# A change to a kernel

A Trainium2 kernel in raw Bass. Each change is traced through the code before it is run; then its result is given, and at the end why.

## The inputs

From the reference program:

~~~python
kernel_name = 'mk_vit_tower_d2_tok_img1024_r4_d17c4e'
~~~

The reference program's inputs, by name, type and shape:

~~~text
x: float32 [16, 3, 96, 96]
L0_tok_W: float32 [256, 768]
L0_tok_b: float32 [256]
L0_tok_cls_token: float32 [1, 1, 256]
L0_tok_pos_embed: float32 [1, 37, 256]
L0_attn_W_kv: float32 [256, 64]
L0_attn_g_kv: float32 [64]
L0_attn_W_kdec: float32 [64, 256]
L0_attn_W_vdec: float32 [64, 256]
L0_attn_W_q: float32 [256, 128]
L0_attn_W_qdec: float32 [128, 256]
L0_attn_W_krope: float32 [256, 512]
L0_attn_W_qrope: float32 [128, 512]
L0_attn_W_o: float32 [256, 256]
L0_ffn_shared_up: float32 [1, 256, 1024]
L0_ffn_shared_down: float32 [1, 1024, 256]
L0_ffn_routed_up: float32 [8, 256, 1024]
L0_ffn_routed_down: float32 [8, 1024, 256]
L0_ffn_router_w: float32 [256, 8]
L1_attn_w_in: float32 [256, 256]
L1_attn_w_x: float32 [256, 96]
L1_attn_w_dt: float32 [64, 256]
L1_attn_b_dt: float32 [256]
L1_attn_A_log: float32 [256, 16]
L1_attn_Dp: float32 [256]
L1_ffn_gate_weight: float32 [64, 256]
L1_ffn_e_bias: float32 [64]
L1_ffn_w1: float32 [64, 128, 256]
L1_ffn_w2: float32 [64, 256, 128]
L1_ffn_w3: float32 [64, 128, 256]
L1_ffn_shared_gate: float32 [256, 256]
L1_ffn_shared_up: float32 [256, 256]
L1_ffn_shared_down: float32 [256, 256]
~~~

## The kernel

This version passes the check below. Parts that the changes do not touch are left out, as marked.

~~~python
from contextlib import ExitStack
import numpy as np
import concourse.bass as bass
from concourse import mybir
F32 = mybir.dt.float32
BF16 = mybir.dt.bfloat16
ALU = mybir.AluOpType
ACT = mybir.ActivationFunctionType
AX = mybir.AxisListType
P = 128
B = 16
T = 37
NT = B * T
NTILE = -(-NT // P)
ROWS = [min(P, NT - P * t) for t in range(NTILE)]
NPAD = NTILE * P
HALF = NT // 2
D = 256
KP = 768 // P
LN_EPS = 1e-5
RMS_EPS = 1e-6
NH, HD, RD = 16, 16, 32
R_KV, R_Q = 64, 128
# ... lines 24 to 26 left out
GROUPS = [(g * GR, min(GR, NT - g * GR)) for g in range(-(-NT // GR))]
NG = len(GROUPS)
# ... lines 29 to 46 left out
NS = 16
R_DT = 64
# ... lines 49 to 68 left out
def vit_tower(nc, A, out):
    ctx = ExitStack()
    with ctx:
# ... lines 72 to 75 left out
        PS = ctx.enter_context(nc.psum_tensor("PS", [P, 8, 512], F32))
        h = sb("h", [P, NTILE, D])
        xn = sb("xn", [P, NTILE, D])
        xT = sb("xT", [P, 2, NPAD])
        stats = sb("stats", [P, NTILE, 6])
        mv = sb("mv", [P, NTILE, 2])
        std = sb("std", [P, NTILE])
        rstd = sb("rstd", [P, NTILE])
# ... lines 84 to 88 left out
        before = sb("before", [P, 8, 8])
# ... lines 90 to 97 left out
        w_x = sb("w_x", [P, 2, R_DT + 2 * NS])
        w_dt = sb("w_dt", [R_DT, D])
        b_dt = sb("b_dt", [P, 2])
        w_inT = sb("w_inT", [P, 2, D])
        sel_f = sb("sel_f", [NS, 2, P])
        BC = 48
        dtlow_w = sb("dtlow_w", [R_DT, D])
        dt_w = sb("dt_w", [P, 2, D])
        bc_w = sb("bc_w", [P, 2, BC])
# ... lines 107 to 148 left out
        ssq = sb("ssq", [P, NTILE])
        rms = sb("rms", [P, NTILE])
# ... lines 151 to 153 left out
        (hT0, xe, xeT, yT, ysb, yg, hTi) = views((P, (FT0, NT)), (HS, (SLOTS0, 2 * D)), (P, (SLOTS0, 2, TS)), (P, (2, TS)),
                                            (HS, (SLOTS0, 2 * D)), (P, (K0, NTILE, D)),
                                                 (P, (FT0, SLOTS0 * TS)))
# ... lines 157 to 176 left out
        gate_k = sb("gate_k", [P, K0, NTILE])
# ... lines 178 to 245 left out
        scan_in = sem("scan_in")
# ... lines 247 to 249 left out
        var_ready = sem("var_ready")
        std_ready = sem("std_ready")
        xn_ready = sem("xn_ready")
        xT_mm = sem("xT_mm")
        xT_lo = sem("xT_lo")
        xT_hi = sem("xT_hi")
# ... lines 256 to 269 left out
        dve_zeroed = sem("dve_zeroed")
# ... lines 271 to 274 left out
        yg_in = [[sem(f"yg_in{k}_{t}") for t in range(NTILE)] for k in range(K0)]
# ... lines 276 to 281 left out
        dtw_mm, dtw_ready = sem("dtw_mm"), sem("dtw_ready")
# ... lines 283 to 313 left out
            else:
                eng.wait_ge(hc_ready, sum(k not in BY_POOL for k in range(n + 1)))
        def out_bank(x, grp):
# ... lines 317 to 322 stand in the diff
        ROWS_IN = 16 * NTILE
        @block.sync
        def _(sp):
# ... lines 326 to 343 left out
            for dst, name in ((w_in[:, :, :], "w_in"), (w_x[:, :, :], "w_x"), (w_dt[:, :], "w_dt"),
                              (b_dt[:, :], "b_dt"), (a_log[:, :, :], "a_log"), (d_p[:, :], "d_p"),
                              (sel[:, :, :], "sel"), (w_inT[:, :, :], "w_inT"), (sel_f[:, :, :], "sel_f")):
                sp.dma_start(dst, A[name]).then_inc(scan_in, 16)
# ... lines 348 to 360 left out
            for t in range(NTILE):
                sp.wait_ge(xn_ready, NTILE + t + 1)
                sp.dma_start(xrow[t * P:t * P + ROWS[t], :], xn[0:ROWS[t], t, :]).then_inc(xg_in, 16)
# ... lines 364 to 389 left out
            for t in range(NTILE):
                sp.wait_ge(xn_ready, 3 * NTILE + t + 1)
                sp.dma_start(xg[t * P:t * P + ROWS[t], 0:D], xn[0:ROWS[t], t, :]).then_inc(xg_in, 16)
# ... lines 393 to 413 left out
            sp.dma_start(xg[4 * P:NT, D:XGW], gates1[0:ROWS[4], 4, :]).then_inc(xg_in, 16)
# ... lines 415 to 426 left out
            for t in range(NTILE):
                if t == 0:
                    sp.wait_ge(acc_added, 3)
# ... lines 430 to 436 stand in the diff
        @block.gpsimd
        def _(pool):
            nc.gpsimd.memset(vpad[:, :, :, :], 0.0).then_inc(pool_zeroed, 1)
            nc.gpsimd.memset(zeros[:, :], 0.0).then_inc(pool_zeroed, 1)
            for k in range(7):
# ... lines 442 to 444 left out
                nc.gpsimd.tensor_tensor(qk[:, u % 2, m, 0, :], r[:, 0, :], r[:, 1, :], ALU.subtract)
                nc.gpsimd.tensor_tensor(qk[:, u % 2, m, 1, :], r[:, 2, :], r[:, 3, :], ALU.add).then_inc(rope_done, 1)
            for u in range(2 * NG):
# ... lines 448 to 450 left out
                nc.gpsimd.tensor_tensor(prob[0:rows, u % PROBS, :, 0:rows], prob[0:rows, u % PROBS, :, 0:rows],
                                        rsum[0:rows, g % 2, 8 * x:8 * x + 8].unsqueeze(2).broadcast_to([rows, 8, rows]),
                                        ALU.mult).then_inc(p_ready, 1)
# ... lines 454 to 462 left out
            for t in range(NTILE):
                for k in range(K0):
                    nc.gpsimd.indirect_dma_start(
                        rows_by_expert, bass.IndirectOffsetOnAxis(ap=slots[0:ROWS[t], k, t:t + 1], axis=0),
                        xn[0:ROWS[t], t, :], None).then_inc(sorted_out, 16)
# ... lines 468 to 480 left out
            def fetch(k):
                for t in range(NTILE):
                    nc.gpsimd.indirect_dma_start(
                        yg[0:ROWS[t], k, t, :], None, rows_by_expert,
                        bass.IndirectOffsetOnAxis(ap=slots[0:ROWS[t], k, t:t + 1], axis=0)).then_inc(yg_in[k][t], 16)
# ... lines 486 to 500 left out
            nc.gpsimd.tensor_tensor(rest[32:32 + NS, :], cT, c3[0:NS, :], ALU.subtract).then_inc(c_rest, 1)
            pool.wait_ge(c_part, 2)
            nc.gpsimd.tensor_tensor(rest[64:64 + NS, :], rest[32:32 + NS, :], c3[32:32 + NS, :], ALU.subtract).then_inc(c_rest, 1)
            pool.wait_ge(inp_part, 1)
            pool.wait_ge(c_rest, 2)
            nc.gpsimd.tensor_tensor(rest[32:32 + NS, :], inpT, inp3[0:NS, :], ALU.subtract).then_inc(inp_rest, 1)
            pool.wait_ge(c_part, 3)
            pool.wait_ge(inp_part, 2)
            nc.gpsimd.tensor_tensor(rest[64:64 + NS, :], rest[32:32 + NS, :], inp3[32:32 + NS, :], ALU.subtract).then_inc(inp_rest, 1)
            pool.wait_ge(inp_rest, 2)
            for n in range(NS):
                pool.wait_ge(cb_ready, n + 1)
                if n in BY_POOL:
                    pool.wait_ge(scanned, 2 * n + 1)
                    pool.wait_ge(hc_used, n - 2)
                    nc.gpsimd.tensor_tensor(hc[:, n % 3, :], hs[:, n % 2, 0, :], cb_sb[:, n % 2, :],
                                            ALU.mult).then_inc(hcg_ready, 1)
# ... lines 518 to 523 left out
                nc.gpsimd.tensor_tensor(hc[:, 3 + n % 3, :], hs[:, n % 2, 1, :], cb_sb[:, n % 2, :],
                                        ALU.mult).then_inc(hcp_ready, 1)
# ... lines 526 to 555 left out
            for q in range(2):
# ... lines 557 to 559 left out
                pool.dma_start(acc_sb[0:ROWS[4], q, 4, :], acc[q][4 * P:NT, :]).then_inc(acc_in, 16)
# ... lines 561 to 563 left out
        def _(act):
            steps = [0]
            def link(ins):
                steps[0] += 1
# ... lines 568 to 577 stand in the diff
                nc.scalar.activation(kvsq[:, t, :], PS[:, KV_BANK[t], 0:R_KV], ACT.Square,
                                     accum_out=ssq[:, t:t + 1]).then_inc(sq_rms_ready, 1)
            act.wait_ge(sq_rms_ready, NTILE)
            nc.scalar.activation(rms[:, :], ssq[:, :], ACT.Sqrt, bias=RMS_EPS, scale=1.0 / R_KV).then_inc(sq_rms_ready, 1)
            act.wait_ge(rrms_qc_ready, 1)
            for t in range(NTILE):
                nc.scalar.activation(kvrow[:, t, :], PS[:, KV_BANK[t], 0:R_KV], ACT.Copy,
                                     scale=rrms[:, t:t + 1]).then_inc(kvrow_kvn_ready, 1)
            act.wait_ge(kvq_mm, NTILE + 2)
            nc.scalar.activation(kvn, PS[0:R_KV, 4:6, :].rearrange("p b n -> p (b n)")[:, 0:NT], ACT.Copy,
                                 scale=g_kv[:, 0:1]).then_inc(kvrow_kvn_ready, 1)
            act.wait_ge(pool_zeroed, 1)
            def v_of(i, g0, n, rows):
                src = PS[0:rows, 4 + i, (g0 % 2) * D:(g0 % 2 + n) * D].rearrange("p (g q r j d) -> p r (g q) j d", g=n, q=2, r=2, j=4)
                dst = vpad[0:rows, g0:g0 + n].rearrange("p g (q r j) c -> p r (g q) j c", q=2, r=2, j=4)
                for r in range(2):
                    last = nc.scalar.copy(dst[:, r, :, :, HD * r:HD * (r + 1)], src[:, r])
                return last
            def keep_v(i):
                act.wait_ge(v_mm, i + 1)
                if i < NG // 2 - 1:
# ... lines 599 to 603 left out
            def exps_of_heads(g):
# ... lines 605 to 608 left out
                for j in range(2):
                    act.wait_ge(max_ready, 2 * g + j + 1)
                    for i in range(4 * j, 4 * j + 4):
                        last = nc.scalar.activation(prob[0:rows, (2 * g) % PROBS, i, 0:rows],
                                                    PS[0:rows, j, (i % 4) * GR:(i % 4) * GR + rows], ACT.Exp,
                                                    bias=mx[0:rows, i:i + 1],
# ... lines 615 to 621 left out
            def keep_transposed(u):
# ... lines 623 to 626 left out
                for q in range(2):
                    k = 2 * u + q
                    act.wait_ge(pt_mm, k + 1)
                    nc.scalar.copy(probT[0:rows, u % 4, 4 * q:4 * q + 4, 0:rows],
                                   PS[0:rows, 4 + k % 2, 0:4 * GR].rearrange("p (c n) -> p c n", c=4)[:, :, 0:rows]).then_inc(pt_ready, 1)
            def keep_output(g):
                c0, rows = GROUPS[g]
                act.wait_ge(pv_mm, g + 1)
                nc.scalar.copy(OT[:, :, c0:c0 + rows],
                               PS[:, 7, 0:2 * GR].rearrange("p (m n) -> p m n", m=2)[:, :, 0:rows]).then_inc(o_ready, 1)
            for g in range(NG):
# ... lines 638 to 640 left out
                    keep_v(2)
                if g >= 2:
                    keep_output(g - 2)
# ... lines 644 to 649 stand in the diff
            keep_output(NG - 1)
            layernorm(1)
            act.wait_ge(route0_step, 1)
# ... lines 653 to 666 left out
                                             PS[:, z, 0:2 * width].rearrange("p (f n) -> p f n", f=2), ACT.Gelu).then_inc(gelu_done, 1)
            with act.Fori(0, big) as i:
                gelus(i, TS)
# ... lines 670 to 685 stand in the diff
            for c in range(2):
                act.wait_ge(dt_mm, c + 1)
                nc.scalar.activation(spa[:, c, :].rearrange("p (b n) -> p b n", b=2), PS[:, 4 + 2 * c:6 + 2 * c, 0:HALF], ACT.Abs,
                                     bias=b_dt[:, c:c + 1]).then_inc(sp_abs, 1)
            for c in range(2):
                act.wait_ge(sp_abs, c + 1)
                nc.scalar.activation(spa[:, c, :], spa[:, c, :], ACT.Exp, scale=-1.0).then_inc(spexp_ready, 1)
            act.wait_ge(spexp_ready, 2)
            for c in range(2):
                nc.scalar.activation(spa[:, c, :], spa[:, c, :], ACT.Ln, bias=1.0).then_inc(sp_ln, 1)
            act.wait_ge(bc_mm, 1)
            nc.scalar.copy(bT.rearrange("p (b n) -> p b n", b=2), PS[0:NS, 4:6, 0:HALF]).then_inc(b_ready, 1)
            nc.scalar.copy(cT.rearrange("p (b n) -> p b n", b=2), PS[32:32 + NS, 4:6, 0:HALF]).then_inc(c_ready, 1)
            act.wait_ge(c_ready, 1)
            nc.scalar.copy(c3[0:NS, :], cT).then_inc(c_part, 1)
            act.wait_ge(a_ready, 1)
            act.wait_ge(ring_ready, 1)
            for n in range(NS):
                for c in range(2):
# ... lines 705 to 709 left out
                    nc.scalar.activation(barA[:, k % BA, :].rearrange("p (b t) -> p b t", b=B)[:, :, 1:T],
                                         dt[:, c, :].rearrange("p (b t) -> p b t", b=B)[:, :, 1:T], ACT.Exp,
                                         scale=a_neg[:, c, n:n + 1]).then_inc(barA_ready, 1)
                if n == 0:
                    act.wait_ge(c_rest, 1)
                    nc.scalar.copy(c3[32:32 + NS, :], rest[32:32 + NS, :]).then_inc(c_part, 1)
                    act.wait_ge(inp_ready, 1)
                    nc.scalar.copy(inp3[0:NS, :], inpT).then_inc(inp_part, 1)
                    act.wait_ge(c_rest, 2)
                    nc.scalar.copy(c3[64:64 + NS, :], rest[64:64 + NS, :]).then_inc(c_part, 1)
                if n == 1:
                    act.wait_ge(inp_rest, 1)
                    nc.scalar.copy(inp3[32:32 + NS, :], rest[32:32 + NS, :]).then_inc(inp_part, 1)
# ... lines 723 to 726 left out
                nc.scalar.copy(cb_sb[:, n % 2, :], PS[:, 5:7, :].rearrange("p b n -> p (b n)")[:, 0:NT]).then_inc(cb_ready, 1)
                if n == 1:
                    act.wait_ge(inp_rest, 2)
                    nc.scalar.copy(inp3[64:64 + NS, :], rest[64:64 + NS, :]).then_inc(inp_part, 1)
            layernorm(3)
# ... lines 732 to 738 left out
            def keep_items(hh, q):
                act.wait_ge(t_mm, hh * 2 + (q + 1))
                nc.scalar.copy(xeT1[:, q, :], PS[:, 6 + q, 0:2 * MC]).then_inc(xeT1_ready, 1)
# ... lines 742 to 747 left out
            with act.Fori(0, mixed) as i:
                for s in range(2):
# ... lines 750 to 757 left out
                    for q in range(2):
                        act.wait_ge(sy_mm, hh * 2 + (GROUP + q + 1))
                        act.wait_ge(acc_done[q], hh * 16 + 16 * ZEROED)
                        nc.scalar.activation(ysp[:, q, :], PS[:, 6 + q, 0:D], ACT.Copy,
                                             scale=gate_cur[:, q:q + 1]).then_inc(ysp_ready, 1)
# ... lines 763 to 766 left out
        def _(dve):
            steps = [0]
            def step(ins):
                steps[0] += 1
                ins.then_inc(dve_step, 1)
            def settle():
                dve.wait_ge(dve_step, steps[0])
# ... lines 774 to 793 stand in the diff
                step(nc.vector.tensor_tensor(cmp_gt[:, :, :, :], sj, se, ALU.is_gt))
                link(nc.vector.tensor_tensor(cmp_eq[:, :, :, :], sj, se, ALU.is_equal))
                link(nc.vector.tensor_tensor(cmp_eq[:, :, :, :].rearrange("p t e j -> p t (e j)"),
                                             cmp_eq[:, :, :, :].rearrange("p t e j -> p t (e j)"),
                                             before[:, :, :].rearrange("p e j -> p (e j)").unsqueeze(1).broadcast_to([P, NTILE, 64]),
                                             ALU.mult))
                link(nc.vector.tensor_tensor(cmp_gt[:, :, :, :], cmp_gt[:, :, :, :], cmp_eq[:, :, :, :], ALU.add))
                link(nc.vector.tensor_reduce(rank[:, :, :], cmp_gt[:, :, :, :], AX.X, ALU.add))
            nc.vector.memset(zerosb[:, :], 0.0).then_inc(dve_zeroed, 1)
            nc.vector.memset(bc_w[:, :, :], 0.0).then_inc(dve_zeroed, 1)
            step(nc.vector.memset(inp3[:, :], 0.0))
            step(nc.vector.memset(c3[:, :], 0.0))
            link(nc.vector.memset(h[:, NTILE - 1, :], 0.0))
            dve.wait_ge(pos_in, 48)
# ... lines 808 to 818 stand in the diff
            settle()
            nc.vector.reciprocal(rrms[:, :], rms[:, :]).then_inc(rrms_qc_ready, 1)
            dve.wait_ge(kvq_mm, NTILE + 1)
# ... lines 822 to 824 left out
            def rope_product(k, j, bank, tab):
                return nc.vector.tensor_tensor(
                    rope_buffer(k)[:, j, :].rearrange("p (n b t) -> p n b t", n=2, t=T),
                    PS[:, bank:bank + 2, 0:HALF].rearrange("p n (b t) -> p n b t", t=T),
                    (ropet if k % 4 >= 2 else ropeq)[:, tab, :].unsqueeze(1).unsqueeze(1).broadcast_to([P, 2, 8, T]), ALU.mult)
# ... lines 830 to 848 left out
            nc.vector.tensor_tensor(qk[:, 1, 3, 0, :], r[:, 0, :], r[:, 1, :], ALU.subtract)
# ... lines 850 to 866 left out
            def invert_sums(u):
# ... lines 868 to 875 left out
                nc.vector.reciprocal(rs, rs).then_inc(sums_ready, 1)
            def add_attention(t):
                dve.wait_ge(wo_mm, t + 1)
                nc.vector.tensor_tensor(h[0:ROWS[t], t, :], PS[0:ROWS[t], WO_BANK[t], 0:D], h[0:ROWS[t], t, :],
# ... lines 880 to 894 stand in the diff
                return v[:, :].unsqueeze(2).broadcast_to([P, NTILE, n])
            link(nc.vector.tensor_reduce(r5[:, :], logits, AX.X, ALU.max))
            nc.vector.tensor_tensor(lg0[:, :, :], logits, over_e(r5), ALU.subtract).then_inc(route0_step, 1)
            dve.wait_ge(r0_exp, 1)
            link(nc.vector.tensor_reduce(r5[:, :], lg0[:, :, :], AX.X, ALU.add))
            link(nc.vector.reciprocal(r5[:, :], r5[:, :]))
            link(nc.vector.tensor_tensor(p0[:, :, :], lg0[:, :, :], over_e(r5), ALU.mult))
            dve.wait_ge(route_in, 10 * 16)
            rank_of(p0[:, :, :])
            nc.vector.scalar_tensor_tensor(chosen0b[:, :, :], rank[:, :, :], float(K0), over_e(validb), ALU.is_lt,
                                           ALU.mult).then_inc(route0_step, 1)
            for tiles in EARLY:
                a, b = tiles[0], tiles[-1] + 1
                nc.vector.tensor_tensor(h[:, a:b, :], h[:, a:b, :], xn[:, a:b, :], ALU.add).then_inc(y_taken, 1)
            step(nc.vector.tensor_tensor(h[:, LATE[0]:NTILE, :], h[:, LATE[0]:NTILE, :], xn[:, LATE[0]:NTILE, :], ALU.add))
# ... lines 910 to 918 left out
            link(nc.vector.tensor_tensor(nitems2[:, :, :], sized[:, :, :],
                                         nitems[:, :].unsqueeze(1).broadcast_to([P, 2, 8]), ALU.mult))
            flat_upto = upto_items[:, :, :].rearrange("p s e -> p (s e)")
            flat_items = nitems2[:, :, :].rearrange("p s e -> p (s e)")
            link(nc.vector.tensor_tensor_scan(flat_upto, ones16[:, :], flat_items, 0.0, ALU.mult, ALU.add))
            link(nc.vector.tensor_tensor(first_slot[:, :, :], upto_items[:, :, :], nitems2[:, :, :], ALU.subtract))
# ... lines 925 to 927 left out
            link(nc.vector.tensor_scalar(first_row[:, :, :], first_slot[:, :, :], float(TS), 1.0, ALU.mult, ALU.add))
            step(nc.vector.tensor_reduce(counts[:, 0:2], place2[:, :, :], AX.X, ALU.add))
            link(nc.vector.tensor_tensor(first_row[:, :, :], first_row[:, :, :], sized[:, :, :], ALU.mult))
# ... lines 931 to 933 left out
            link(nc.vector.tensor_tensor(slot_of[:, :, :], slot_of[:, :, :], chosen0b[:, :, :], ALU.mult))
            for t in range(NTILE):
                step(nc.vector.max(slots8[:, t, :], slot_of[:, t, :]))
            settle()
# ... lines 938 to 940 left out
            for s in range(SLOTS0):
                step(nc.vector.scalar_tensor_tensor(in_reach[:, s, :, :], two, float(TS * (s + 1)), two, ALU.is_le, ALU.mult))
# ... lines 943 to 979 left out
            link(nc.vector.scalar_tensor_tensor(last_first[:, :], flat_items[0:1, :], 0.0,
                                                     first_slot[0:1, :, :].rearrange("p s e -> p (s e)"), ALU.is_gt, ALU.mult))
# ... lines 982 to 986 left out
            for k in range(K0):
                link(nc.vector.tensor_tensor(rank[:, :, :], slot_of[:, :, :],
                                             slots8[:, :, k:k + 1].broadcast_to([P, NTILE, 8]), ALU.is_equal))
                link(nc.vector.tensor_tensor(rank[:, :, :], rank[:, :, :], p0[:, :, :], ALU.mult))
                link(nc.vector.tensor_reduce(gate_k[:, k, :], rank[:, :, :], AX.X, ALU.add))
# ... lines 992 to 999 left out
            for grp, tiles in enumerate(EARLY):
                dve.wait_ge(y_mm, grp + 1)
                for t in tiles:
                    last = nc.vector.tensor_tensor(h[0:ROWS[t], t, :], PS[0:ROWS[t], 4 + grp, (t % 2) * D:(t % 2 + 1) * D],
                                                   h[0:ROWS[t], t, :], ALU.add)
                last.then_inc(y_taken, 1)
            def keep_sums(i, width):
                for s in range(SLOTS0):
# ... lines 1008 to 1014 left out
                    for j, n in enumerate(PART[width]):
# ... lines 1016 to 1021 left out
            dve.wait_ge(y_taken, 2 * NE)
            def add_late(t):
# ... lines 1024 to 1041 stand in the diff
            for c in range(2):
                dve.wait_ge(sp_abs, c + 1)
                nc.vector.tensor_scalar(spb[:, c, :].rearrange("p (b n) -> p b n", b=2), PS[:, 4 + 2 * c:6 + 2 * c, 0:HALF],
                                        b_dt[:, c:c + 1], 0.0, ALU.add, ALU.max).then_inc(sp_taken, 1)
            dve.wait_ge(sp_taken, 2)
            nc.vector.tensor_scalar(spb, spb, DT_MAX - DT_MIN, DT_MIN, ALU.mult, ALU.add).then_inc(sp_max, 1)
# ... lines 1048 to 1051 left out
            for c in range(2):
                dve.wait_ge(sp_ln, c + 1)
                nc.vector.scalar_tensor_tensor(dt[:, c, :], spa[:, c, :], DT_MAX - DT_MIN, spb[:, c, :], ALU.mult,
# ... lines 1055 to 1057 left out
                nc.vector.tensor_tensor(dtu[:, c, :], dt[:, c, :], u[:, c, :], ALU.mult).then_inc(dtu_ready, 1)
            for c in range(2):
                last = nc.vector.tensor_scalar(du[:, c, :], u[:, c, :], d_p[:, c:c + 1], None, ALU.mult)
# ... lines 1061 to 1063 left out
            nc.vector.tensor_tensor(inpT.rearrange("p (b n) -> p b n", b=2), PS[0:NS, 6:8, 0:HALF],
                                    bT.rearrange("p (b n) -> p b n", b=2), ALU.mult).then_inc(inp_ready, 1)
            IB = PS[:, 3:5, :].rearrange("p b n -> p (b n)")[:, 0:NT]
            for n in range(NS):
                dve.wait_ge(ib_mm, n + 1)
                for c in range(2):
# ... lines 1070 to 1075 left out
                    nc.vector.tensor_tensor_scan(hs[:, n % 2, c, :], barA[:, k % BA, :], IB, 0.0, ALU.mult, ALU.add).then_inc(scanned, 1)
                if n not in BY_POOL:
                    dve.wait_ge(cb_ready, n + 1)
                    dve.wait_ge(scanned, 2 * n + 1)
# ... lines 1080 to 1091 stand in the diff
                    nc.vector.tensor_tensor(hT1[:, slot, n * HALF:(n + 1) * HALF], silu_g[:, n, :], PS[:, 2 * n + 1, 0:HALF],
                                            ALU.mult).then_inc(hT_ready, 1)
            def add_output(x, gate, grps=(0, 1, 2)):
                for grp in grps:
# ... lines 1096 to 1098 left out
                    for t in tiles:
                        y = PS[0:ROWS[t], out_bank(x, grp), (t % 2) * D:(t % 2 + 1) * D]
                        if gate is None:
                            last = nc.vector.tensor_tensor(h[0:ROWS[t], t, :], y, h[0:ROWS[t], t, :], ALU.add)
                        else:
                            last = nc.vector.scalar_tensor_tensor(h[0:ROWS[t], t, :], y, gate(t), h[0:ROWS[t], t, :],
                                                                  ALU.mult, ALU.add)
# ... lines 1106 to 1115 left out
            settle()
# ... lines 1117 to 1120 left out
            link(nc.vector.tensor_tensor(tmp[:, :, :].rearrange("p t (g e) -> p (t g) e", g=NGRP),
                                         sfc[:, :, :].rearrange("p t (g e) -> p (t g) e", g=NGRP),
                                         gscore[:, :, :].rearrange("p t g -> p (t g)").unsqueeze(2).broadcast_to([P, NTILE * NGRP, 8]),
                                         ALU.mult))
            for t in range(NTILE):
                step(nc.vector.max(top8[:, t, :], tmp[:, t, :]))
            settle()
            for t in range(NTILE):
                step(nc.vector.match_replace(tmp[:, t, :], top8[:, t, :], tmp[:, t, :], REMOVED))
            settle()
            link(nc.vector.tensor_scalar(chosen[:, :, :], tmp[:, :, :], REMOVED, None, ALU.is_equal))
            nc.vector.tensor_copy(chosenb[:, :, :], chosen[:, :, :]).then_inc(choice_ready, 1)
            step(nc.vector.tensor_tensor(scores[:, :, :], scores[:, :, :], chosen[:, :, :], ALU.mult))
# ... lines 1134 to 1137 left out
            link(nc.vector.tensor_tensor(active[:, 1:2], active[:, 1:2], active[:, 0:1], ALU.subtract))
# ... lines 1139 to 1142 left out
            nc.vector.tensor_scalar(onehot[:, ND1:NLIST], place[:, :], upto_n[:, 1:2], active[:, 1:2], ALU.is_equal,
                                    ALU.mult).then_inc(route1_step, 1)
# ... lines 1145 to 1168 left out
            nc.vector.scalar_tensor_tensor(gates1[:, :, 1:NR1 + 1], earlier, float(CAP), scores[:, :, :],
                                           ALU.is_lt, ALU.mult).then_inc(choice_ready, 1)
# ... lines 1171 to 1209 left out
            with dve.Fori(0, mixed) as i:
                for s in range(2):
# ... lines 1212 to 1223 left out
                    for q in range(2):
# ... lines 1225 to 1227 left out
                        nc.vector.tensor_tensor(hTs[:, q, :], sgs[:, q, :], PS[:, 6 + q, 3 * MC:4 * MC], ALU.mult).then_inc(hTs_ready, 1)
# ... lines 1229 to 1239 left out
            for q in range(2):
                dve.wait_ge(acc_in, 64)
                nc.vector.tensor_tensor(h[:, 0:4, :], h[:, 0:4, :], acc_sb[:, q, 0:4, :], ALU.add).then_inc(acc_added, 1)
                nc.vector.tensor_tensor(h[0:ROWS[4], 4, :], h[0:ROWS[4], 4, :], acc_sb[0:ROWS[4], q, 4, :], ALU.add).then_inc(acc_added, 1)
# ... lines 1244 to 1246 left out
        def _(pe):
            mm = nc.tensor.matmul
            def keep_busy(bank, n):
                for _ in range(n):
                    mm(PS[:, bank, :], zerosb[:, 0:P], zerosb[:, :], start=True, stop=True)
            def transpose_xn(l, fill=0):
                for t in range(NTILE):
                    pe.wait_ge(xn_ready, NTILE * l + t + 1)
# ... lines 1255 to 1264 stand in the diff
            keep_busy(7, 7)
            def embed(k, t):
                return mm(PS[0:ROWS[t], t, 0:D], patches[:, k, t * P:t * P + ROWS[t]], wtok[:, k, :], start=k == 0, stop=k == KP - 1)
# ... lines 1268 to 1275 left out
                embed(KP - 1, t).then_inc(embed_mm, 1)
            pe.wait_ge(pos_in, 48)
            keep_busy(7, 16)
# ... lines 1279 to 1284 stand in the diff
            for n in range(2):
                for c in range(2):
                    last = mm(PS[:, 2 + n, 0:HALF], wq[:, c, :], xT[:, c, half(n)], start=c == 0, stop=c == 1)
            last.then_inc(kvq_mm, 1)
            for t in range(NTILE):
                pe.wait_ge(kvrow_kvn_ready, t + 1)
                last = nc.tensor.transpose(PS[0:R_KV, 4 + t // 4, (t % 4) * P:(t % 4 + 1) * P], kvrow[:, t, :], ident[:, :])
# ... lines 1292 to 1294 left out
            for u in range(4):
                p = u // 2
                for part in range(3):
# ... lines 1298 to 1303 left out
                    for n in range(2):
                        if u % 2 == 0:
                            last = mm(PS[:, bank + n, 0:HALF], wqa[:, m, :] if part else wqb[:, p, :], qc[:, half(n)], start=True, stop=True)
                        else:
                            for c in range(2):
                                last = mm(PS[:, bank + n, 0:HALF], wkar[:, c, m, :] if part else wkbr[:, c, p, :], xT[:, c, half(n)],
# ... lines 1310 to 1376 left out
            def project_out(t):
# ... lines 1378 to 1380 left out
                        pe.wait_ge(h_attn, t)
                else:
                    pe.wait_ge(exp_ready, 3 * NG - 1)
# ... lines 1384 to 1393 stand in the diff
                    project_out(2)
                if g == 0:
                    pe.wait_ge(v_ready, 3)
                transpose_p(2 * g)
# ... lines 1398 to 1405 stand in the diff
            times_v(NG - 1)
            project_out(4)
            keep_busy(7, 10)
# ... lines 1409 to 1414 stand in the diff
            def rows_of_slots(s):
                pe.wait_ge(route0_step, 3 + s)
                for j in range(2):
# ... lines 1418 to 1423 left out
            for f in range(FT0):
# ... lines 1425 to 1427 left out
                for n in range(2):
                    for c in range(2):
                        last = mm(PS[:, 2 * z + n, 0:HALF], w0up[:, SHARED, c, f * P:(f + 1) * P], xT[:, c, half(n)],
# ... lines 1431 to 1444 left out
            for grp, tiles in enumerate(EARLY):
                pe.wait_ge(y_taken, grp + 1)
                for t in tiles:
                    for f in range(FT0):
                        if t == 0:
                            pe.wait_ge(gelu_done, f + 1)
                        last = mm(PS[0:ROWS[t], 4 + grp, (t % 2) * D:(t % 2 + 1) * D],
                                  hT0[:, f, t * P:t * P + ROWS[t]], w0dn[:, SHARED, f, :], start=f == 0, stop=f == FT0 - 1)
                last.then_inc(y_mm, 1)
            def transpose_item(s, width):
                for j, n in enumerate(PART[width]):
# ... lines 1456 to 1464 left out
            def item_pair(i, width):
                for s in range(SLOTS0):
# ... lines 1467 to 1485 left out
                    for c in range(2):
                        pe.wait_ge(yT_ready, i * (SLOTS0 * 2) + (2 * s + c + 1))
                        for j, n in enumerate(PART[width]):
# ... lines 1489 to 1496 left out
            for t in LATE:
                for f in range(FT0):
# ... lines 1499 to 1517 stand in the diff
            pe.wait_ge(dtw_ready, 3)
# ... lines 1519 to 1524 stand in the diff
                last.then_inc(dt_mm, 1)
            for c in range(2):
                for n in range(2):
                    for k in range(2):
                        last = mm(PS[:, 2 * c + n, 0:HALF], w_in[:, k, c * P:(c + 1) * P], xT[:, k, half(n)], start=k == 0, stop=k == 1)
                last.then_inc(u_mm, 1)
            pe.wait_ge(sp_taken, 1)
            for n in range(2):
                for k in range(2):
                    last = mm(PS[0:BC, 4 + n, 0:HALF], bc_w[:, k, :], xT[:, k, half(n)], start=k == 0, stop=k == 1)
# ... lines 1535 to 1537 left out
            for k in range(2):
                pe.wait_ge(dtu_ready, k + 1)
                for n in range(2):
                    last = mm(PS[0:NS, 6 + n, 0:HALF], a_neg[:, k, :], dtu[:, k, half(n)], start=k == 0, stop=k == 1)
# ... lines 1542 to 1545 left out
            def add_to_y(src, c):
                for t in range(NTILE):
                    last = mm(PS[0:ROWS[t], t // 2, (t % 2) * D + c * P:(t % 2) * D + (c + 1) * P],
                              src[:, t * P:t * P + ROWS[t]], ident[:, :], start=False, stop=False, skip_group_check=True)
# ... lines 1550 to 1559 left out
            for n in range(NS):
# ... lines 1561 to 1581 left out
            add_products(NS - 2)
            add_products(NS - 1)
            for bank in range(3):
                last = mm(PS[:, bank, :], zerosb[:, 0:P], zerosb[:, :], start=False, stop=True, skip_group_check=True)
            last.then_inc(yscan_mm, 1)
# ... lines 1587 to 1592 stand in the diff
            def expert_up(s, halves=(0, 1)):
                for n in halves:
                    for j in range(2):
                        for c in range(2):
                            w = (2 * j + c) * F1
                            last = mm(PS[:, 2 * n + j, 0:HALF], w1s[:, s, w:w + F1], xT[:, c, half(n)], start=c == 0, stop=c == 1)
                    last.then_inc(gu_mm, 1)
            def expert_down(s, x, grps=(0, 1, 2)):
                for grp in grps:
# ... lines 1602 to 1604 left out
                    for t in tiles:
                        last = mm(PS[0:ROWS[t], out_bank(x, grp), (t % 2) * D:(t % 2 + 1) * D],
                                  hT1[:, s, t * P:t * P + ROWS[t]], w1s[:, s, 4 * F1:4 * F1 + D], start=True, stop=True)
# ... lines 1608 to 1726 left out
    before = np.broadcast_to(np.tril(np.ones((8, 8), f), -1), (P, 8, 8))
# ... lines 1728 to 1759 left out
    I = {k: np.asarray(v) for k, v in inputs.items()}
# ... lines 1761 to 1813 left out
~~~

## The check

Each version is built for the chip and then run in the instruction-level simulator with its race detector on. The run must end, and the outputs must be finite and agree with the reference within bounds. A version can fail by a data race, a semaphore race, a deadlock, NaN or inf, wrong values, a read of memory that it has not written, or a refusal by the build. The simulator fills memory that was never written with NaN and refuses most reads of bytes that still belong to an earlier tile. The race detector takes semaphore waits and drains, with what follows from them, as order. Queue order serves between TensorE's matmuls and transposes, except in the row-tile case below; on another engine it does not order a compute instruction's write after an earlier compute instruction's read, whatever the distance. It also counts as data races, when nothing orders them, two engines on one PSUM bank and 32-partition quadrant, reads included; two matmuls from different row tiles of one tiling mode into one bank and quadrant; and two Pool instructions in which different Q7 cores both read or both write the same 16 partitions, the cores being counted from each operand's start partition. A wait on an engine's compute instruction covers its earlier compute instructions. Most reads of SBUF or PSUM bytes last written under another tensor's name are refused, padding included.

## Change 1, to the kernel above

~~~diff
--- before.py
+++ after.py
@@ -317,6 +317,7 @@
             return 6 if grp == 2 and isinstance(x, int) and x < 2 else (4, 5, 4)[grp]
         def first_half(i, s):
             return i * 2 + s
+        LN_PARTS = ((0, 4), (4, NTILE))
         EARLY = [(0, 1)]
         LATE = [2, 3, 4]
         NE = len(EARLY)
@@ -430,7 +431,7 @@
                 sp.wait_ge(y1_taken, total * (3 * SLOTS1) + (12 + t // 2 + 1))
                 sp.dma_start(out[t * P:t * P + ROWS[t], :], h[0:ROWS[t], t, :]).then_inc(out_done, 16)
             sp.wait_ge(out_done, 16 * NTILE)
-        KV_BANK = (0, 1, 6, 7, 5)
+        KV_BANK = (0, 6, 7, 5, 1)
         WO_BANK = (6, 6, 6, 0, 1)
         def rope_buffer(k):
             return rt_c if k % 3 == 2 else rt[:, k % 3]
@@ -568,10 +569,12 @@
                 ins.then_inc(act_step, 1)
                 act.wait_ge(act_step, steps[0])
             def layernorm(l):
-                act.wait_ge(var_ready, l + 1)
-                nc.scalar.activation(std[:, :], mv[:, :, 1], ACT.Sqrt, bias=LN_EPS).then_inc(std_ready, 1)
-                act.wait_ge(xT_mm, l + 1)
-                nc.scalar.copy(xT[:, 1, :], PS[:, 2:4, :].rearrange("p b n -> p (b n)")[:, 0:NPAD]).then_inc(xT_hi, 1)
+                for p, (a, b) in enumerate(LN_PARTS):
+                    act.wait_ge(var_ready, 2 * l + p + 1)
+                    nc.scalar.activation(std[:, a:b], mv[:, a:b, 1], ACT.Sqrt, bias=LN_EPS).then_inc(std_ready, 1)
+                for p, (a, b) in enumerate(LN_PARTS):
+                    act.wait_ge(xT_mm, 2 * l + p + 1)
+                    nc.scalar.copy(xT[:, 1, a * P:b * P], PS[:, 2 + p, 0:(b - a) * P]).then_inc(xT_hi, 1)
             layernorm(0)
             for t in range(NTILE):
                 act.wait_ge(kvq_mm, t + 1)
@@ -644,6 +647,8 @@
                 if g:
                     keep_transposed(2 * g - 1)
                 exps(2 * g + 1)
+                if g == NG - 1:
+                    nc.scalar.activation(rms[:, :], ssq[:, :], ACT.Sqrt, bias=RMS_EPS, scale=1.0 / R_KV)
                 keep_transposed(2 * g)
             keep_output(NG - 2)
             keep_transposed(2 * NG - 1)
@@ -670,16 +675,6 @@
             with act.Fori(big, iters0) as i:
                 gelus(i, TSS)
             nc.scalar.activation(rms[:, :], ssq[:, :], ACT.Sqrt, bias=RMS_EPS, scale=1.0 / R_KV)
-            act.wait_ge(dtw_mm, 1)
-            nc.scalar.copy(dtlow_w[:, :], PS[0:R_DT, 4, 0:D]).then_inc(dtw_ready, 1)
-            act.wait_ge(dtw_mm, 2)
-            act.wait_ge(dve_zeroed, 2)
-            for w in range(2):
-                last = nc.scalar.copy(bc_w[:, :, 32 * w:32 * w + NS],
-                                      PS[:, 5, 0:4 * NS].rearrange("p (k w n) -> p k w n", k=2, w=2)[:, :, w, :])
-            last.then_inc(dtw_ready, 1)
-            act.wait_ge(dtw_mm, 3)
-            nc.scalar.copy(dt_w[:, :, :].rearrange("p k n -> p (k n)"), PS[:, 3, :]).then_inc(dtw_ready, 1)
             layernorm(2)
             act.wait_ge(scan_in, 9 * 16)
             nc.scalar.activation(a_neg[:, :, :], a_log[:, :, :], ACT.Exp).then_inc(a_exp, 1)
@@ -774,20 +769,23 @@
             def link(ins):
                 step(ins)
                 settle()
-            def layernorm(l, with_stats=False):
-                for t in range(0 if with_stats else NTILE):
-                    step(nc.vector.bn_stats(stats[:, t, :], h[:, t, :]))
+            def layernorm(l, last_tile):
                 settle()
-                for t in range(NTILE):
+                for t in range(*LN_PARTS[0]):
                     last = nc.vector.bn_aggr(mv[:, t, :], stats[:, t, :])
                 last.then_inc(var_ready, 1)
-                dve.wait_ge(std_ready, l + 1)
-                link(nc.vector.reciprocal(rstd[:, :], std[:, :]))
-                for t in range(NTILE):
-                    nc.vector.tensor_scalar(xn[:, t, :], h[:, t, :], mv[:, t, 0:1], rstd[:, t:t + 1],
-                                            ALU.subtract, ALU.mult).then_inc(xn_ready, 1)
-                dve.wait_ge(xT_mm, l + 1)
-                nc.vector.tensor_copy(xT[:, 0, :], PS[:, 0:2, :].rearrange("p b n -> p (b n)")[:, 0:NPAD]).then_inc(xT_lo, 1)
+                last_tile()
+                settle()
+                nc.vector.bn_aggr(mv[:, NTILE - 1, :], stats[:, NTILE - 1, :]).then_inc(var_ready, 1)
+                for p, (a, b) in enumerate(LN_PARTS):
+                    dve.wait_ge(std_ready, 2 * l + p + 1)
+                    link(nc.vector.reciprocal(rstd[:, a:b], std[:, a:b]))
+                    for t in range(a, b):
+                        nc.vector.tensor_scalar(xn[:, t, :], h[:, t, :], mv[:, t, 0:1], rstd[:, t:t + 1],
+                                                ALU.subtract, ALU.mult).then_inc(xn_ready, 1)
+                for p, (a, b) in enumerate(LN_PARTS):
+                    dve.wait_ge(xT_mm, 2 * l + p + 1)
+                    nc.vector.tensor_copy(xT[:, 0, a * P:b * P], PS[:, p, 0:(b - a) * P]).then_inc(xT_lo, 1)
             def rank_of(score):
                 sj = score.unsqueeze(2).broadcast_to([P, NTILE, 8, 8])
                 se = score.unsqueeze(3).broadcast_to([P, NTILE, 8, 8])
@@ -808,11 +806,13 @@
             for t in range(NTILE):
                 step(nc.vector.tensor_tensor(h[0:ROWS[t], t, :], pos_rows[0:ROWS[t], t, :], cls_rows[0:ROWS[t], t, :], ALU.add))
             settle()
-            for t in range(NTILE):
+            def add_embedding(t):
                 dve.wait_ge(embed_mm, t + 1)
                 link(nc.vector.tensor_tensor(h[0:ROWS[t], t, :], PS[0:ROWS[t], t, 0:D], h[0:ROWS[t], t, :], ALU.add))
                 step(nc.vector.bn_stats(stats[:, t, :], h[:, t, :]))
-            layernorm(0, with_stats=True)
+            for t in range(NTILE - 1):
+                add_embedding(t)
+            layernorm(0, lambda: add_embedding(NTILE - 1))
             step(nc.vector.memset(mx[:, :], 0.0))
             step(nc.vector.memset(rsum[:, :, :], 0.0))
             dve.wait_ge(sq_rms_ready, NTILE + 1)
@@ -880,15 +880,30 @@
                                         ALU.add).then_inc(h_attn, 1)
                 dve.wait_ge(h_attn, t + 1)
                 step(nc.vector.bn_stats(stats[:, t, :], h[:, t, :]))
+            def keep_scan_weights(g):
+                if g == 0:
+                    dve.wait_ge(dtw_mm, 1)
+                    nc.vector.tensor_copy(dtlow_w[:, :], PS[0:R_DT, 7, 0:D]).then_inc(dtw_ready, 1)
+                if g == 1:
+                    dve.wait_ge(dtw_mm, 2)
+                    dve.wait_ge(dve_zeroed, 2)
+                    for w in range(2):
+                        last = nc.vector.tensor_copy(bc_w[:, :, 32 * w:32 * w + NS],
+                                                     PS[:, 6, 0:4 * NS].rearrange("p (k w n) -> p k w n", k=2, w=2)[:, :, w, :])
+                    last.then_inc(dtw_ready, 1)
+                if g == 2:
+                    dve.wait_ge(dtw_mm, 3)
+                    nc.vector.tensor_copy(dt_w[:, :, :].rearrange("p k n -> p (k n)"), PS[:, 6, :]).then_inc(dtw_ready, 1)
             for g in range(NG):
                 shift_scores(g)
+                keep_scan_weights(g)
                 invert_sums(2 * g)
                 if g >= 4:
                     add_attention(g - 4)
                 invert_sums(2 * g + 1)
-            for t in range(NG - 4, NTILE):
+            for t in range(NG - 4, NTILE - 1):
                 add_attention(t)
-            layernorm(1, with_stats=True)
+            layernorm(1, lambda: add_attention(NTILE - 1))
             dve.wait_ge(route0_mm, 1)
             logits = PS[:, 7, 0:NTILE * 8].rearrange("p (t e) -> p t e", t=NTILE)
             def over_e(v, n=8):
@@ -1024,18 +1039,21 @@
                 dve.wait_ge(late_mm, t - LATE[0] + 1)
                 step(nc.vector.tensor_tensor(h[0:ROWS[t], t, :], PS[0:ROWS[t], t - LATE[0], 0:D], h[0:ROWS[t], t, :], ALU.add))
                 settle()
-            for k in (1, 0):
-                for t in range(NTILE):
-                    if k == 0 and t < len(LATE):
-                        add_late(LATE[t])
-                    dve.wait_ge(yg_in[k][t], 16)
-                    step(nc.vector.scalar_tensor_tensor(h[0:ROWS[t], t, :], yg[0:ROWS[t], k, t, :],
-                                                        gate_k[0:ROWS[t], k, t:t + 1], h[0:ROWS[t], t, :],
-                                                        ALU.mult, ALU.add))
-                    settle()
-                    if k == 0:
-                        step(nc.vector.bn_stats(stats[:, t, :], h[:, t, :]))
-            layernorm(2, with_stats=True)
+            def add_routed(k, t):
+                dve.wait_ge(yg_in[k][t], 16)
+                link(nc.vector.scalar_tensor_tensor(h[0:ROWS[t], t, :], yg[0:ROWS[t], k, t, :],
+                                                    gate_k[0:ROWS[t], k, t:t + 1], h[0:ROWS[t], t, :],
+                                                    ALU.mult, ALU.add))
+            def close_tile(t):
+                if t in LATE:
+                    add_late(t)
+                add_routed(0, t)
+                step(nc.vector.bn_stats(stats[:, t, :], h[:, t, :]))
+            for t in range(NTILE):
+                add_routed(1, t)
+            for t in range(NTILE - 1):
+                close_tile(t)
+            layernorm(2, lambda: close_tile(NTILE - 1))
             dve.wait_ge(a_exp, 1)
             nc.vector.tensor_scalar(a_neg[:, :, :], a_neg[:, :, :], -1.0, None, ALU.mult).then_inc(a_ready, 1)
             nc.vector.memset(barA.rearrange("p r (b t) -> p r b t", b=B)[:, :, :, 0:1], 0.0).then_inc(ring_ready, 1)
@@ -1080,12 +1098,14 @@
                     if n >= 3:
                         dve.wait_ge(hc_used, n - 2)
                     nc.vector.tensor_tensor(hc[:, n % 3, :], hs[:, n % 2, 0, :], cb_sb[:, n % 2, :], ALU.mult).then_inc(hc_ready, 1)
+            def add_scan(t):
+                link(nc.vector.tensor_tensor(h[0:ROWS[t], t, :], PS[0:ROWS[t], t // 2, (t % 2) * D:(t % 2 + 1) * D],
+                                             h[0:ROWS[t], t, :], ALU.add))
+                step(nc.vector.bn_stats(stats[:, t, :], h[:, t, :]))
             dve.wait_ge(yscan_mm, 1)
-            for t in range(NTILE):
-                step(nc.vector.tensor_tensor(h[0:ROWS[t], t, :], PS[0:ROWS[t], t // 2, (t % 2) * D:(t % 2 + 1) * D],
-                                             h[0:ROWS[t], t, :], ALU.add))
-            settle()
-            layernorm(3)
+            for t in range(NTILE - 1):
+                add_scan(t)
+            layernorm(3, lambda: add_scan(NTILE - 1))
             def hidden(x, slot, halves=(0, 1)):
                 for n in halves:
                     dve.wait_ge(silu_ready, x * 2 + (n + 1))
@@ -1255,10 +1275,12 @@
                     for c in range(2):
                         last = nc.tensor.transpose(PS[:, 2 * c + t // 4, (t % 4) * P:(t % 4 + 1) * P],
                                                    xn[:, t, c * P:(c + 1) * P], ident[:, :])
-                last.then_inc(xT_mm, 1)
+                    if t in (NTILE - 2, NTILE - 1):
+                        last.then_inc(xT_mm, 1)
                 keep_busy(7, fill)
-                pe.wait_ge(xT_lo, l + 1)
-                pe.wait_ge(xT_hi, l + 1)
+            def need_xT(l, p):
+                pe.wait_ge(xT_lo, 2 * l + p + 1)
+                pe.wait_ge(xT_hi, 2 * l + p + 1)
             def half(n):
                 return slice(n * HALF, (n + 1) * HALF)
             pe.wait_ge(dve_zeroed, 1)
@@ -1279,6 +1301,8 @@
             transpose_xn(0, 4)
             pe.wait_ge(attn_in, 9 * 16)
             for t in range(NTILE):
+                if t in (0, NTILE - 1):
+                    need_xT(0, t // (NTILE - 1))
                 for c in range(2):
                     last = mm(PS[:, KV_BANK[t], 0:R_KV], xT[:, c, t * P:(t + 1) * P], wkv[:, c, :], start=c == 0, stop=c == 1)
                 last.then_inc(kvq_mm, 1)
@@ -1384,10 +1408,30 @@
                 for m in range(2):
                     last = mm(PS[0:ROWS[t], WO_BANK[t], 0:D], OT[:, m, t * P:t * P + ROWS[t]], wo[:, m, :], start=m == 0, stop=m == 1)
                 last.then_inc(wo_mm, 1)
+            def scan_low_weights():
+                for e in range(2):
+                    last = mm(PS[0:R_DT, 7, 0:D], w_x[:, e, 0:R_DT], w_inT[:, e, :], start=e == 0, stop=e == 1)
+                last.then_inc(dtw_mm, 1)
+            def scan_bc_weights():
+                for k in range(2):
+                    for e in range(2):
+                        last = mm(PS[:, 6, k * 2 * NS:(k + 1) * 2 * NS], w_inT[:, e, k * P:(k + 1) * P], w_x[:, e, R_DT:R_DT + 2 * NS],
+                                  start=e == 0, stop=e == 1)
+                last.then_inc(dtw_mm, 1)
+            def scan_dt_weights():
+                pe.wait_ge(dtw_ready, 2)
+                for k in range(2):
+                    last = mm(PS[:, 6, k * D:(k + 1) * D], dtlow_w[:, k * P:(k + 1) * P], w_dt[:, :], start=True, stop=True)
+                last.then_inc(dtw_mm, 1)
             keep_busy(7, 4)
+            pe.wait_ge(scan_in, 9 * 16)
+            scan_low_weights()
             for g in range(NG):
-                if g < 4:
-                    keep_busy(6 if g else 7, (4, 6, 5, 4)[g])
+                if g == 1:
+                    pe.wait_ge(dtw_ready, 1)
+                    keep_busy(7, 6)
+                if g == 2:
+                    scan_dt_weights()
                 if g + 1 < NG:
                     next_scores(g + 1)
                 else:
@@ -1398,8 +1442,11 @@
                 if g:
                     times_v(g - 1)
                 else:
-                    keep_busy(6, 7)
+                    scan_bc_weights()
+                    keep_busy(6, 2)
                 transpose_p(2 * g + 1)
+                if g == 2:
+                    pe.wait_ge(dtw_ready, 3)
                 if g in (3, 4):
                     project_out(g - 3)
             project_out(3)
@@ -1409,6 +1456,8 @@
             transpose_xn(1, 5)
             pe.wait_ge(route_in, 10 * 16)
             for t in range(NTILE):
+                if t in (0, NTILE - 1):
+                    need_xT(1, t // (NTILE - 1))
                 for c in range(2):
                     last = mm(PS[:, 7, 8 * t:8 * t + 8], xT[:, c, t * P:(t + 1) * P], rw0[:, c, :], start=c == 0, stop=c == 1)
             last.then_inc(route0_mm, 1)
@@ -1499,19 +1548,6 @@
                     last = mm(PS[0:ROWS[t], t - LATE[0], 0:D], hT0[:, f, t * P:t * P + ROWS[t]], w0dn[:, SHARED, f, :],
                               start=f == 0, stop=f == FT0 - 1)
                 last.then_inc(late_mm, 1)
-            pe.wait_ge(scan_in, 9 * 16)
-            for e in range(2):
-                last = mm(PS[0:R_DT, 4, 0:D], w_x[:, e, 0:R_DT], w_inT[:, e, :], start=e == 0, stop=e == 1)
-            last.then_inc(dtw_mm, 1)
-            for k in range(2):
-                for e in range(2):
-                    last = mm(PS[:, 5, k * 2 * NS:(k + 1) * 2 * NS], w_inT[:, e, k * P:(k + 1) * P], w_x[:, e, R_DT:R_DT + 2 * NS],
-                              start=e == 0, stop=e == 1)
-            last.then_inc(dtw_mm, 1)
-            pe.wait_ge(dtw_ready, 1)
-            for k in range(2):
-                last = mm(PS[:, 3, k * D:(k + 1) * D], dtlow_w[:, k * P:(k + 1) * P], w_dt[:, :], start=True, stop=True)
-            last.then_inc(dtw_mm, 1)
             for t in range(1, NTILE):
                 pe.wait_ge(yg_in[0][t], 16)
                 keep_busy(7, 4)
@@ -1519,6 +1555,8 @@
             transpose_xn(2, 4)
             for c in range(2):
                 for n in range(2):
+                    if c == 0:
+                        need_xT(2, n)
                     for k in range(2):
                         last = mm(PS[:, 4 + 2 * c + n, 0:HALF], dt_w[:, k, c * P:(c + 1) * P], xT[:, k, half(n)],
                                   start=k == 0, stop=k == 1)
@@ -1587,6 +1625,8 @@
             keep_busy(7, 24)
             transpose_xn(3, 4)
             for t in range(NTILE):
+                if t in (0, NTILE - 1):
+                    need_xT(3, t // (NTILE - 1))
                 for c in range(2):
                     last = mm(PS[:, 7, NR1 * t:NR1 * (t + 1)], xT[:, c, t * P:(t + 1) * P], gw1[:, c, :], start=c == 0, stop=c == 1)
             last.then_inc(route1_mm, 1)
~~~

### Trace

1. Hunks in order.
 - 317: new `LN_PARTS` = (0,4),(4,5).
 - 430: `KV_BANK` becomes (0,6,7,5,1).
 - 568: ACT layernorm in two parts; `var_ready`, `std_ready`, `xT_mm`, `xT_hi`; banks 2 and 3.
 - 644: an extra ACT Sqrt into `rms` at g = NG-1.
 - 670: ACT copies of `dtlow_w`, `bc_w`, `dt_w` removed (banks 4, 5, 3).
 - 774: DVE layernorm in two parts with a `last_tile` callback; `xT_lo`; banks 0 and 1.
 - 808: `add_embedding`.
 - 880: `keep_scan_weights` on DVE, banks 7, 6, 6; `add_attention(4)` becomes a callback.
 - 1024: `add_routed`, `close_tile`.
 - 1080: `add_scan` with its own `bn_stats`.
 - 1255: PE `xT_mm` twice per layernorm; `need_xT`.
 - 1279: `need_xT(0, ...)`.
 - 1384, 1398: scan weight matmuls into banks 7 and 6 within attention; `keep_busy` calls changed.
 - 1409, 1519, 1587: `need_xT` for l = 1, 2, 3.
 - 1499: old scan weight matmuls removed.

2. Layernorm counts. DVE increments `var_ready` after `bn_aggr` of tiles 0..3 and again after tile 4: 2 per layer. ACT waits 2l+1 then 2l+2, and increments `std_ready` twice; DVE waits 2l+1, 2l+2. For l=0 that is 1,2; for l=3, 7,8. PE increments `xT_mm` at t=3 and t=4, and both copies wait for 2l+p+1. `xT_lo` and `xT_hi` each rise by 2 and `need_xT` asks 2l+p+1. Each semaphore has one incrementing engine in the printed lines. Counts agree.

3. Could part 0 read something unfinished? The opening `settle()` covers `bn_stats` 0..3; `last_tile()` and a second `settle()` cover tile 4. The `xn` writes of part 1 wait for `std_ready` 2l+2, which follows the tile 4 `bn_aggr`. ACT reads `mv[:, 0:4, 1]` while DVE writes `mv[:, 4, :]`: disjoint bytes. `rstd` is settled by `link`. Closed.

4. Banks of the transposes. Tiles 0..3 go to banks 0 and 2, tile 4 to banks 1 and 3 (`2 * c + t // 4`). While DVE reads bank 0 and ACT bank 2, PE's transposes write 1 and 3 only. The copies read `PS[:, p, 0:512]` then 128 columns of bank 1, giving `xT` 0:512 and 512:640. Sound.

5. `KV_BANK`: is any bank still being read when PE writes it? After `need_xT(0,0)` PE writes banks 0, 6, 7, 5; DVE and ACT may still be reading 1 and 3. Tile 4 uses bank 1, behind `need_xT(0,1)`, which needs `xT_lo` ≥ 2. The later transposes of `kvrow` reach bank 5 only at t=4, behind `kvrow_kvn_ready` ≥ 5, after ACT has read tile 3's bank 5. Ordered by those waits.

6. l = 1, 2, 3. Route matmuls for tiles 0..3 read `xT` columns 0:512 after part 0. For l=2, n=0 reads columns 0:296 after part 0, n=1 reads 296:592 after part 1. Closed by the `c == 0` calls, which precede c=1.

7. Residual updates. `close_tile` adds the late product for tiles 2, 3, 4 (banks 0, 1, 2) behind `late_mm` 1, 2, 3, then the routed row, each linked, then the stats. Every read of banks 0..2 precedes the first `xn` of layer 2, so the transposes follow. ACT's reads of bank 3 in the gelus precede its Sqrt, whose `std_ready` leads to `xn_ready` and PE. `add_scan` links before `bn_stats`. No fault here.

8. ACT's extra Sqrt into `rms`: its only printed reader is `nc.vector.reciprocal(rrms[:, :], rms[:, :])`, before `rrms_qc_ready`, which ACT already waited on. Closed.

9. First scan product. PE runs `keep_busy(7, 4)`, waits for `scan_in` 144, writes `PS[0:64, 7, 0:256]` and raises `dtw_mm` to 1. DVE at g=0 copies it and raises `dtw_ready` to 1. The g=0 `keep_busy(7, ...)` has been removed, and `times_v` starts at g=1, after `pe.wait_ge(dtw_ready, 1)`. Bank 7 is protected in the printed lines.

10. Second scan product, on PE at g=0. The v banks are 4, 5, 6, and `pe.wait_ge(v_ready, 3)` releases bank 6. Then the else branch issues
 `scan_bc_weights()`
 `keep_busy(6, 2)`.
 The first writes `PS[:, 6, 0:32]` and `PS[:, 6, 32:64]` and raises `dtw_mm` to 2 on its fourth matmul. Does the filler leave those columns alone? `keep_busy` is `mm(PS[:, bank, :], zerosb[:, 0:P], zerosb[:, :], start=True, stop=True)`: all 512 columns of bank 6, 128 partitions, product zero. With start it overwrites, as the Trainium skill says of a first matmul in its page on PSUM. So columns 0:64 become zero.

11. Does anything hold the filler back until the copy? DVE at g=1 does `dve.wait_ge(dtw_mm, 2)`, then reads `PS[:, 6, 0:4 * NS]` for w = 0 and 1, and raises `dtw_ready` to 2. Between `scan_bc_weights()` and `keep_busy(6, 2)` PE has no wait. Its next wait on `dtw_ready` is for 1, at g=1, which the dtlow copy meets; the wait for 2 stands only in `scan_dt_weights` at g=2. So the read is not ordered before the filler.

12. Is the read ordered after the filler by chance? `dtw_mm` ≥ 2 is met by the bc matmul, before the filler. `shift_scores(1)` comes ahead of the copy; its body is left out, but its input, the scores of group 1, is issued by `next_scores(1)` early in PE's g=0, before the filler. A wait on that covers only earlier PE work. The printed semaphores give no edge from the filler to the copy. Even if a hidden one existed, the copy would then read zeros, so `bc_w`, B and C would be zero and the values wrong.

13. PE writing bank 6 while VectorE reads it, same quadrants, is both a read/write conflict on the same bytes and a bank conflict; the Trainium skill's PSUM page says the hardware neither arbitrates nor stalls here.

14. Third product: `scan_dt_weights` waits for `dtw_ready` 2, writes all of bank 6, and PE at g=2 waits for `dtw_ready` 3 before `project_out(0)` at g=3 uses bank 6. DVE's copy follows `dtw_mm` 3. PE's wait for 2 at g=2 needs only DVE's g=1, fed by scores issued at g=0; no cycle appears. `dt_w` is ready long before the dt matmuls.

15. Weighing. The layernorm split, the bank permutation and the moved semaphores close. The fault is `keep_busy(6, 2)` directly after `scan_bc_weights()`: an unordered PE overwrite of bank 6 against DVE's copy into `bc_w`. The race is there on any schedule under the printed waits; wrong values from zeroed B and C come second. The forecast is a data race.

Verdict before the run: it fails with a data race (chance of passing: 4 in 100).

### Result

The version failed with a data race.

~~~text
PsumBankConflict: PSUM bank conflict (core 0): DVE READ(PS) and the earlier PE WRITE(PS) both use PSUM bank 6, partitions 0-31, and nothing orders them: the earlier instruction is PE instruction #228 and engine DVE is only synchronized with PE instructions through #226.
Prior Instruction I-3740 :  PE Matmult out=[dt.float32@PS_set+3072:[[4096, 128], [1, 512]]] in=[dt.bfloat16@zerosb_set:[[512, 128], [1, 512]], dt.bfloat16@zerosb_set:[[512, 128], [1, 128]]] start_tensor_calc=True stop_tensor_calc=True tile_size=(128, 128) tile_position=(0, 0) 
Current Instruction I-1847 : DVE TensorCopy wait:S[dve_zeroed]>=2 out=[dt.float32@bc_w_set:[[96, 128], [48, 2], [1, 16]]] in=[dt.float32@PS_set+3072:[[4096, 128], [32, 2], [1, 16]]] 
~~~

## Trying a fix

Step 11 already found this. The message's prior matmul is `keep_busy(6, 2)`: `zerosb` operands, 512 columns at `PS_set+3072`, which is 6 * 512. The DVE `TensorCopy` into `bc_w_set` is known ordered only after PE #226, not #228. The filler must precede the product.

~~~diff
--- before.py
+++ after.py
@@ -1443,6 +1443,6 @@
                     times_v(g - 1)
                 else:
+                    keep_busy(6, 2)
                     scan_bc_weights()
-                    keep_busy(6, 2)
                 transpose_p(2 * g + 1)
                 if g == 2:
~~~

Bank 6 is free for the filler after `v_ready` 3. The product then overwrites its zeros, and `dtw_mm` 2 covers the filler as earlier PE work. PE's next printed write of bank 6 waits for `dtw_ready` 2, which follows the copy. No count or wait changes, so no new cycle arises. The remaining risk is a second fault that this one hid, in the left-out score or softmax lines or the split layernorm. Chance of passing: 87 in 100.

The patched version passed the check.

The run confirms the swap and shows no second fault behind the first; the patched version was not run on a chip. The patch cures the fault: the `bc_w` product is now the last PE write of bank 6 before the wait for `dtw_ready` 2, so it also survives. The order is one cure and not the only one, as "must precede" had it: fillers in a bank that no other engine is using would also avoid the fault. No wait is added and both fillers stay. All that is given up is the product's place ahead of the two fillers.

## Why change 1 failed

The deciding rule, from the message and the Trainium skill's page on PSUM, is that two engines may not touch one bank and quadrant unordered. Before the change the seven fillers of `keep_busy(6, 7)` at g=0 came with no result in bank 6 awaiting a copy in the printed lines, and the scan products used banks 4, 5 and 3, with the next printed fillers in bank 7. A chip could be harmed, depending on timing: that page gives `PSUM_COLLISION` and wrong reads.

The trace in hindsight. The forecast was right, and by the real cause. Steps 10 and 11 decided it, and step 13 named the bank conflict that the message prints.

Step 12 leaned on the left-out body of `shift_scores`; the message settles that doubt, since it finds the copy ordered after neither filler's completion. The step's second outcome, `bc_w` read as zeros, was not seen in a run, which stopped at the race; in the patched version it cannot arise from these fillers, because they come first. The closings of steps 2 to 9 and 14 agree with the pass of the patched version, which keeps those lines, though parts of steps 7 and 9 rest on left-out code.

To carry over. When another engine evacuates a result from a PSUM bank and quadrant, check every later matmul into that bank and quadrant, fillers included, whichever columns it writes. One that follows the matmul carrying the increment must be ordered after the evacuation, unless it leaves the result's columns alone and the evacuating engine waits for it too, because that increment covers only PE work up to its own matmul.
